# A change to a kernel

A Trainium2 kernel in raw Bass. Each change is traced through the code before it is run; then its result is given, and at the end why.

## The kernel

This version passes the check below. Parts that the changes do not touch are left out, as marked.

~~~python
from contextlib import ExitStack
import concourse.bass as bass
from concourse import mybir
F32 = mybir.dt.float32
F16 = mybir.dt.float16
I16 = mybir.dt.int16
I32 = mybir.dt.int32
U32 = mybir.dt.uint32
ALU = mybir.AluOpType
ACT = mybir.ActivationFunctionType
AX = mybir.AxisListType
P = 128
BATCH = 16
SEQ = 256
HID = 256
NH = 4
DH = HID // NH
FF = 768
HALVES = SEQ // P
KT = HID // P
UNROLL = 4
PAIR = 2
PAIRS = BATCH // PAIR
# ... lines 24 to 26 left out
SCORES = NH * (SEQ + P)
CH = 512
CHUNKS = BATCH * SEQ // CH
FT = FF // P
SLOT = FT * CH
PAIRC = 2 * CH
# ... lines 33 to 38 stand in the diff
NORM_EPS = 1e-6
TINY = 1e-12
W_UNIT = 4096.0
Q_UNIT = 256.0
NEVER = 1.0e30
def bass_xattn_ffn(nc, x, ctx_nat, ctx_t, gate_w, gate_b, norm_scale, w_gate, w_up, w_down, out):
    x1_dram = nc.dram_tensor("x1_spill", (PAIRS, P, PAIR * HALVES * HID), F32, kind="Internal").ap()
    max_dram = nc.dram_tensor("running_max", (BATCH * NH, SEQ), F32, kind="Internal").ap()
    up_dram = nc.dram_tensor("up_spill", (4, P, SLOT), F32, kind="Internal").ap()
    es = ExitStack()
    with es:
        def sb(name, shape, dt=F32):
            return es.enter_context(nc.sbuf_tensor(name, shape, dt))
        def sem(name):
            return es.enter_context(nc.semaphore(name))
        A_TMP = 8 * SLOT
        A_X = 12 * SLOT
        arena = sb("arena", [P, A_X + BATCH * HALVES * HID])
        def at(off, n):
            return arena[:, off:off + n]
        def at_dyn(off, n):
            return arena[:, bass.ds(off, n)]
# ... lines 61 to 67 left out
        wg_parts = wg_area[:, 0:2 * KT * FF].rearrange("p (i k f) -> p i k f", i=2, k=KT)
        wu_parts = sb("wu_parts", [P, 2, KT, FF], F16)
        wd_parts = sb("wd_parts", [P, 2, FT, HID], F16)
        gates = sb("gates", [P, HALVES, BATCH, GC])
        scale_row = sb("scale_row", [P, HID])
        ident = sb("ident", [P, P])
        tri = sb("tri", [P, P])
        ones = sb("ones", [P, P])
# ... lines 76 to 79 left out
        a_nat = sb("a_nat", [P, HALVES, BATCH * NH])
        floor_nat = sb("floor_nat", [P, HALVES, BATCH * NH])
        run_max = sb("run_max", [BATCH * NH, SEQ])
# ... lines 83 to 93 left out
        xmax = sb("xmax", [P, BATCH])
        gmax = sb("gmax", [P, CHUNKS * FP])
        umax = sb("umax", [P, CHUNKS * FP])
        gsmax = sb("gsmax", [P, CHUNKS * FP])
        omax = sb("omax", [P, CHUNKS * FP])
        red = sb("red", [P, 8])
        allmax = sb("allmax", [P, 8])
        sc = sb("sc", [P, 32])
        q_nat = [at(A_TMP + i * 512, 512) for i in range(2)]
# ... lines 103 to 112 stand in the diff
            at(A_TMP + i * P, P).rearrange("p (s b h) -> p s b h", s=HALVES, b=BATCH) for i in range(7)]
        a_row = at(A_TMP + 1024, SEQ)[0:BATCH * NH, :]
        max_bc = [at(A_TMP + i * 1024, 1024).rearrange("p (h s) -> p h s", h=NH) for i in range(2)]
        max_hi = [at(A_TMP + 2048 + i * 512, 512).rearrange("p (h s) -> p h s", h=NH) for i in range(2)]
        decay = [at(A_TMP + 3072 + i * SCORES, SCORES) for i in range(2)]
        head = [at(A_TMP + 6144 + i * 512, 512) for i in range(2)]
        square = at(A_TMP + 7168, 512)
        xn = [at(A_TMP + 7680 + i * 512, 512) for i in range(2)]
        v_aug = [at(A_TMP + 8704 + i * PAIR * HALVES * NH * VC, PAIR * HALVES * NH * VC)
                 .rearrange("p (b s h c) -> p b s h c", b=PAIR, s=HALVES, h=NH) for i in range(2)]
        x_int = [at(A_TMP + i * 512, 512).bitcast(I16) for i in range(2)]
# ... lines 124 to 133 left out
        def col(i):
            return sc[:, i:i + 1]
        psum = es.enter_context(nc.psum_tensor("psum", [P, 8, CH], F32))
        bank = [psum[:, i, :] for i in range(8)]
# ... lines 138 to 141 left out
        consts_loaded = sem("consts_loaded")
        w_loaded = sem("w_loaded")
        consts_set = sem("consts_set")
        tri_zero = sem("tri_zero")
        ident_zero = sem("ident_zero")
        w_step = sem("w_step")
# ... lines 148 to 153 stand in the diff
        w_hi = sem("w_hi")
        w_parts = sem("w_parts")
        stats_raw = sem("stats_raw")
        stats_done = sem("stats_done")
        rstd_eps = sem("rstd_eps")
        rstd_ready = sem("rstd_ready")
# ... lines 160 to 164 left out
        scores_ready = sem("scores_ready")
        scores_evac = sem("scores_evac")
# ... lines 167 to 187 left out
        m_cs = sem("m_cs")
        m_csc = sem("m_csc")
        m_a = sem("m_a")
        m_at = sem("m_at")
        m_ac = sem("m_ac")
# ... lines 193 to 195 left out
        m_add = sem("m_add")
# ... lines 197 to 273 left out
        ctx_loaded = [sem(f"ctx_loaded{i}") for i in range(BATCH // UNROLL)]
# ... lines 275 to 280 left out
        def due(count):
            return not isinstance(count, int) or count > 0
        def apart(eng, count):
            if not isinstance(count, int):
                eng.sem_inc(passed, 1)
        def over_batches(eng, steps, tail=0):
            for b in range(UNROLL):
                steps(b, b)
            with eng.Fori(1, BATCH // UNROLL) as it:
                for u in range(UNROLL):
                    steps(it * UNROLL + u, u)
            for b in range(BATCH, BATCH + tail):
                steps(b, b % UNROLL)
        def lagging(part, lag, b, u):
            n = b - lag
            if isinstance(b, int) and not 0 <= n < BATCH:
                return
            part(n, (u - lag) % UNROLL)
# ... lines 299 to 306 left out
        def x_of(n, half):
            off = A_X + n * (HALVES * HID) + half * HID
            return at(off, HID) if isinstance(n, int) else at_dyn(off, HID)
        def x_batch(n):
            off = A_X + n * (HALVES * HID)
            return at(off, HALVES * HID) if isinstance(n, int) else at_dyn(off, HALVES * HID)
        def ctx_of(n):
            off = A_CTX + n * (KT * SEQ)
# ... lines 315 to 318 left out
        def chunk_xq(c, part, k):
            o = c * (4 * CH) + part * (2 * CH) + k * CH
            return xq[:, o:o + CH] if isinstance(c, int) else xq[:, bass.ds(o, CH)]
        block = es.enter_context(nc.Block())
        @block.sync
        def _(sp):
            sp.dma_start(gate_w_raw[:, :, :].rearrange("p k g -> p (k g)"), gate_w).then_inc(consts_loaded, 16)
            sp.dma_start(gate_bias[:, :], gate_b.partition_broadcast(P)).then_inc(consts_loaded, 16)
            sp.dma_start(scale_row[:, :], norm_scale.partition_broadcast(P)).then_inc(consts_loaded, 16)
            def x_pair(b):
                off = A_X + b * (HALVES * HID)
# ... lines 330 to 340 stand in the diff
            def load_x(g):
                for p in range(UNROLL // PAIR):
                    if due(g * 16):
# ... lines 344 to 349 stand in the diff
                for i in range(PAIR):
# ... lines 351 to 359 stand in the diff
            sp.wait_ge(m_floor, 1)
            def load_max(n, u):
                if due((n - 1) * 2):
                    sp.wait_ge(exp_done, (n - 1) * 2)
                rows = max_dram[n * NH:(n + 1) * NH, :] if isinstance(n, int) else max_dram[bass.ds(n * NH, NH), :]
                sp.dma_start(max_bc[u % 2].rearrange("p h s -> p (h s)"),
                             rows.rearrange("h s -> (h s)").partition_broadcast(P)).then_inc(max_loaded[u % 2], 16)
            def loads3(g):
# ... lines 368 to 374 stand in the diff
                        store_x1(g - 1, u)
            def store_x1(g, u):
                if isinstance(g, int) and g < 0:
                    return
# ... lines 379 to 385 stand in the diff
                store_x1(BATCH // UNROLL - 1, u)
            for c in range(4):
                sp.wait_ge(umax_done, (c + 1) * FP)
                sp.dma_start(up_dram[c, :, :], at((c + 8) * SLOT, SLOT)).then_inc(up_spilled[c], 16)
            for c in range(4):
                sp.wait_ge(up_spilled[c], 16)
            sp.wait_ge(u_psum, CHUNKS * FP)
            for c in range(4):
                if c >= 2:
                    sp.wait_ge(o_first, c - 1)
                    sp.wait_ge(o_rest, (FP - 1) * (c - 1))
                sp.dma_start(at(O_SLOTS[c + 4] * SLOT, SLOT), up_dram[c, :, :]).then_inc(up_back[c], 16)
            sp.wait_ge(omax_done, CHUNKS * FP)
            def store_y(k):
                sp.wait_ge(yo_ready, (k + 1) * 4)
                sp.dma_start(out[ORDER[k], :, :], y_out[k % 2]).then_inc(y_stored[k % 2], 16)
            for k in range(CHUNKS):
                if due((k - 1) * 4):
                    sp.wait_ge(yo_ready, (k - 1) * 4)
                sp.dma_start(x1_in[k % 2], x1_dram[ORDER[k], :, :]).then_inc(x1_back[k % 2], 16)
# ... lines 406 to 408 left out
            for i in range(2):
                sp.wait_ge(y_stored[i], 16 * CHUNKS // 2)
        @block.gpsimd
        def _(pool):
            pool.memset(ident[:, :], 0.0).then_inc(ident_zero, 1)
            pool.memset(tri[:, :], 1.0).then_inc(tri_zero, 1)
# ... lines 415 to 417 left out
            pool.affine_select(out=ident[:, :], in_=ident[:, :], compare_op=ALU.not_equal, fill=1.0, base=0,
                               pattern=[[-1, P]], channel_multiplier=1)
            pool.wait_ge(tri_zero, 1)
            pool.affine_select(out=tri[:, :], in_=tri[:, :], compare_op=ALU.is_ge, fill=0.0, base=0,
                               pattern=[[1, P]], channel_multiplier=-1).then_inc(consts_set, 1)
            def rstd1(n, v):
                s = v % 2
                pool.wait_ge(stats_done, n + 1)
                apart(pool, n + 1)
                pool.tensor_scalar(rstd[:, s, :, :], mean_var[:, s, :, 1:2], LN_EPS, None, ALU.add).then_inc(rstd_eps, 1)
# ... lines 428 to 442 stand in the diff
                loads = (n // UNROLL + 1) * 32 if isinstance(n, int) else v_count(v)
                pool.wait_ge(v_loaded[p], loads)
                apart(pool, loads)
                mean = gates[:, :, n, 2 * NH:GC] if isinstance(n, int) else gates[:, :, bass.ds(n, 1), 2 * NH:GC].rearrange("p s b h -> p s (b h)")
                pool.tensor_copy(v_aug[p][:, v % PAIR, :, :, DH + 1], mean).then_inc(v_ready, 1)
            def masks(n, v):
                s = v % 2
                loads = (n // 2 + 1) * 16 if isinstance(n, int) else max_count(v)
                pool.wait_ge(max_loaded[s], loads)
                apart(pool, loads)
                pool.affine_select(out=max_hi[s], in_=max_bc[s][:, :, P:SEQ], compare_op=ALU.is_ge, fill=NEVER, base=0,
# ... lines 454 to 466 left out
            def residual(n, v):
# ... lines 468 to 471 left out
                pool.tensor_tensor(h2, h2, scale_row[:, :].unsqueeze(1).broadcast_to([P, HALVES, HID]), ALU.mult).then_inc(ys_ready, 1)
                pool.wait_ge(ys_ready, n + 1)
                apart(pool, n + 1)
                pool.tensor_tensor(x_batch(n), x_batch(n), head[s], ALU.add).then_inc(x1_ready, 1)
            def rstd2(n, v):
# ... lines 477 to 479 left out
                pool.tensor_scalar(rstd[:, s, :, :], mean_var[:, s, :, 1:2], LN_EPS, None, ALU.add).then_inc(rstd2_eps, 1)
# ... lines 481 to 497 left out
            def over_partitions(i, local, everywhere):
                pool.wait_ge(local, 1)
                pool.partition_all_reduce(allmax[:, i:i + 1], red[:, i:i + 1], P, bass.bass_isa.ReduceOp.max).then_inc(everywhere, 1)
# ... lines 501 to 509 left out
            def combine_rest(k, gate_slot, up_slot):
                for j in range(1, FP):
                    pool.wait_ge(gsq_rest, k * (FP - 1) + j)
                    apart(pool, k * (FP - 1) + j)
                    pool.wait_ge(uq_ready, k * FP + (j + 1))
                    apart(pool, k * FP + (j + 1))
                    pool.tensor_tensor(int_pair(up_slot, j), int_pair(gate_slot, j), int_pair(up_slot, j), ALU.mult).then_inc(o_rest, 1)
            combine_rest(0, 4, O_SLOTS[0])
            with pool.Fori(1, 4) as k:
                combine_rest(k, k + 4, k + 8)
            for k in range(4, CHUNKS):
                combine_rest(k, k - 4, O_SLOTS[k])
# ... lines 522 to 533 stand in the diff
                    apart(act, (n - 1) * 2)
                act.activation(c_parts[v % 2][:, 0:KT * SEQ], ctx_of(n), ACT.Copy, scale=col(MUL_C)).then_inc(c_hi, 1)
            def query_high(n, v):
                act.wait_ge(q_trans, n + 1)
                apart(act, n + 1)
                if due((n - 1) * 2):
                    act.wait_ge(scores_ready, (n - 1) * 2)
                    apart(act, (n - 1) * 2)
                act.activation(q_parts[v % 2][:, 0:KT * SEQ], bank[v % 2][:, :], ACT.Copy, scale=Q_UNIT).then_inc(q_hi, 1)
            def evac_gates(n, v):
# ... lines 544 to 547 left out
                act.activation(dst, bank[2][:, 0:HALVES * 2 * GW].rearrange("p (s g) -> p s g", s=HALVES), ACT.Copy).then_inc(gates_evac, 1)
            def evac_scores(n, v):
                for key_half in range(HALVES):
                    width = 2 * (SEQ - key_half * P)
                    act.wait_ge(scores_ready, n * 2 + (key_half + 1))
                    apart(act, n * 2 + (key_half + 1))
                    act.activation(scores_of(n, key_half * NH * SEQ, 2 * width).rearrange("p (i n) -> p i n", i=2),
                                   psum[:, 3 + 2 * key_half:5 + 2 * key_half, 0:width], ACT.Copy,
                                   scale=col(FAC_S)).then_inc(scores_evac, 1)
            def step1(b, u):
                lagging(context_high, 1, b, u)
                lagging(query_high, 1, b, u)
                lagging(evac_gates, 2, b, u)
# ... lines 561 to 574 stand in the diff
            def decays_low(n, v):
                s = v % 2
                act.wait_ge(masked, n + 1)
                apart(act, n + 1)
                if due(n - 1):
                    act.wait_ge(pv_done, n - 1)
                    apart(act, n - 1)
                for h in range(NH):
                    last = act.activation(decay[s][:, place(h) * SEQ:(place(h) + 1) * SEQ], max_bc[s][:, h, :], ACT.Exp,
                                          bias=a_col(0, n, h), scale=-1.0)
# ... lines 585 to 598 left out
            def evac_xnt(n, v):
                act.wait_ge(xnt_psum, n + 1)
                apart(act, n + 1)
                act.activation(scores_of(n, 0, 512), bank[4 + v % 2][:, :], ACT.Copy).then_inc(xnt_ready, 1)
# ... lines 603 to 608 left out
            def quant_x(c):
# ... lines 610 to 614 left out
                act.activation(x_int[0].rearrange("p (k b t) -> p b k t", k=KT, b=PAIR),
                               v.rearrange("p (b n) -> p b n", b=PAIR)[:, :, 0:512].rearrange("p b (k t) -> p b k t", k=KT),
                               ACT.Copy, scale=col(INV_X)).then_inc(xi_ready, 1)
            def evac_proj(psum_sem, evac_sem, c, slot):
                for j in range(FP):
                    act.wait_ge(psum_sem, c * FP + (j + 1))
                    apart(act, c * FP + (j + 1))
                    act.activation(slot_pair(slot, j), bank_pair[j], ACT.Copy).then_inc(evac_sem, 1)
# ... lines 623 to 628 left out
            def gate_chain(c, up_slot):
                for j in range(FP):
                    act.activation(int_pair(c, j), slot_pair(c, j), ACT.Copy, scale=col(INV_G)).then_inc(gq_ready, 1)
                    act.wait_ge(u_psum, c * FP + (j + 1))
                    apart(act, c * FP + (j + 1))
                    act.activation(slot_pair(up_slot, j), bank_pair[j], ACT.Copy).then_inc(u_evac, 1)
# ... lines 635 to 639 left out
                    act.activation(sig[j], int_pair(c, j), ACT.Sigmoid, scale=col(SG)).then_inc(sig_ready, 1)
# ... lines 641 to 647 left out
            def quant(k, gate_slot, up_slot):
                for j in range(FP):
                    if j > 0:
                        g = int_pair(gate_slot, j)
                        act.activation(g, g, ACT.Copy, scale=col(INV_GS)).then_inc(gsq_rest, 1)
                    act.activation(int_pair(up_slot, j), slot_pair(up_slot, j), ACT.Copy, scale=col(INV_U)).then_inc(uq_ready, 1)
# ... lines 654 to 661 left out
            for k in range(CHUNKS):
                for j in range(2):
                    if due(2 * k + j - 1):
                        act.wait_ge(op_ready, 2 * k + j - 1)
                        apart(act, 2 * k + j - 1)
                    act.activation(o_int[j], at(O_SLOTS[k] * SLOT + j * SLOT // 2, SLOT // 2).bitcast(I32), ACT.Copy,
                                   scale=col(INV_O)).then_inc(oi_ready, 1)
# ... lines 669 to 686 stand in the diff
                for k in range(KT):
                    for half in range(HALVES):
                        last = pe.transpose(bank[s][:, k * SEQ + half * P:k * SEQ + (half + 1) * P],
                                            q_nat[s][:, half * HID + k * P:half * HID + (k + 1) * P], ident[:, :])
                last.then_inc(q_trans, 1)
            def gates_and_scores(n, v):
                s = v % 2
                ct, qt = (t[s].rearrange("p (i k t) -> p i k t", i=2, k=KT) for t in (c_parts, q_parts))
                if due(n):
# ... lines 696 to 708 left out
                for key_half in range(HALVES):
                    if due((n - 1) * 2 + (key_half + 1)):
                        pe.wait_ge(scores_evac, (n - 1) * 2 + (key_half + 1))
                    width = SEQ - key_half * P
                    for hp in range(NH // 2):
                        for i, (cp, qp) in enumerate(((0, 0), (0, 1), (1, 0))):
                            for odd in range(2):
                                r = DH * odd
                                last = pe.matmul(bank[3 + 2 * key_half + odd][:, hp * width:(hp + 1) * width],
                                                 ct[r:r + DH, cp, hp, key_half * P:(key_half + 1) * P],
                                                 qt[r:r + DH, qp, hp, key_half * P:SEQ], start=(i == 0), stop=(i == 2))
                    last.then_inc(scores_ready, 1)
            def step1(b, u):
                lagging(transposes, 1, b, u)
# ... lines 723 to 728 stand in the diff
            pe.matmul(bank[0][:, 0:C], tri[:, :], lfv[:, 0, :], start=True, stop=True)
            pe.matmul(bank[0][:, C:2 * C], tri[:, :], lfv[:, 1, :], start=True, stop=False)
            pe.matmul(bank[0][:, C:2 * C], ones[:, :], lfv[:, 0, :], start=False, stop=True).then_inc(m_cs, 1)
            pe.wait_ge(m_a, 1)
            for half in range(HALVES):
                last = pe.transpose(bank[1][0:C, half * P:(half + 1) * P], a_nat[:, half, :], ident[:, :])
            last.then_inc(m_at, 1)
            pe.wait_ge(m_scan, 1)
# ... lines 737 to 742 stand in the diff
                    pe.wait_ge(v_ready, n + 1)
                    if due(n - 1):
                        pe.wait_ge(head_ready, n - 1)
                pe.wait_ge(c_ready, 2 * n + (half + 1))
                for h in range(NH):
                    o = bank[2 * s + half][:, h * VC:(h + 1) * VC]
                    last = pe.matmul(o, decay[s][:, place(h) * SEQ + half * P:place(h) * SEQ + (half + 1) * P],
                                     v_aug[v // PAIR][:, v % PAIR, 0, h, :], start=True, stop=(half == 0))
                    if half == 1:
                        last = pe.matmul(o, decay[s][:, NH * SEQ + place(h) * P:NH * SEQ + (place(h) + 1) * P],
                                         v_aug[v // PAIR][:, v % PAIR, 1, h, :], start=False, stop=True)
# ... lines 754 to 785 left out
            pe.wait_ge(w_parts, 9)
            pe.wait_ge(xnt_ready, BATCH)
# ... lines 788 to 814 left out
        def _(dve):
            dve.wait_ge(consts_loaded, 48)
            dve.tensor_reduce(red[:, 6:7], gate_w_raw[:, :, :], AX.XY, ALU.max, apply_absolute_value=True).then_inc(gw_max, 1)
            dve.tensor_copy(gate_w_sum[:, KT:2 * KT, :], gate_w_raw[:, 0:KT, :])
            dve.tensor_tensor(gate_w_sum[:, 0:KT, :], gate_w_raw[:, KT:2 * KT, :], gate_w_raw[:, 2 * KT:3 * KT, :],
                              ALU.add).then_inc(gw_sum, 1)
            dve.memset(gate_w_parts[:, :, :], 0.0).then_inc(gw_zero, 1)
# ... lines 822 to 864 stand in the diff
                dve.tensor_reduce(xmax[:, i:i + 1], at(A_CTX + i * n, n), AX.X, ALU.max, apply_absolute_value=True).then_inc(c_max, 1)
            dve.wait_ge(c_max, BATCH // UNROLL)
            dve.tensor_reduce(red[:, 7:8], xmax[:, 0:BATCH // UNROLL], AX.X, ALU.max).then_inc(gc_rowmax, 1)
            dve.wait_ge(gc_allmax, 1)
            dve.tensor_scalar(sc[:, P2_G:P2_C + 1].bitcast(U32), allmax[:, 6:8].bitcast(U32), 0x7F800000, None,
                              ALU.bitwise_and).then_inc(gate_scale_step, 1)
            dve.wait_ge(gate_scale_step, 1)
            dve.tensor_scalar(sc[:, P2_G:P2_C + 1], sc[:, P2_G:P2_C + 1], 2.0 ** -60, None, ALU.max).then_inc(gate_scale_step, 1)
            dve.wait_ge(gate_scale_step, 2)
            dve.reciprocal(sc[:, MUL_G:MUL_C + 1], sc[:, P2_G:P2_C + 1]).then_inc(gate_scale_step, 1)
            dve.wait_ge(gate_scale_step, 3)
            dve.tensor_scalar(sc[:, MUL_G:MUL_C + 1], sc[:, MUL_G:MUL_C + 1], W_UNIT, None, ALU.mult).then_inc(gate_scale_step, 1)
            dve.tensor_scalar(sc[:, FAC_G:FAC_C + 1], sc[:, P2_G:P2_C + 1], 1.0 / W_UNIT, None, ALU.mult).then_inc(gate_scale_step, 1)
# ... lines 878 to 887 left out
            dve.tensor_tensor(gate_w_parts[:, :, GC:GC + 2 * NH], gate_w_sum[:, :, :], gate_w_parts[:, :, 0:2 * NH],
                              ALU.subtract).then_inc(gw_ready, 1)
            reg = [None]
            def stats(n, v):
                s, p = v % 2, v // PAIR
                dve.wait_ge(x_loaded[p], 16 * (n // UNROLL + 1) if isinstance(n, int) else reg[0] * 16 + 16)
# ... lines 894 to 901 left out
            def norm_q(n, v):
# ... lines 903 to 908 left out
            def query_low(n, v):
                s = v % 2
                dve.wait_ge(q_hi, n + 1)
                dve.scalar_tensor_tensor(q_parts[s][:, KT * SEQ:], bank[s][:, :], Q_UNIT, q_parts[s][:, 0:KT * SEQ],
                                         ALU.mult, ALU.subtract).then_inc(qt_ready, 1)
            def context_low(n, v):
                s = v % 2
                dve.wait_ge(c_hi, n + 1)
                dve.scalar_tensor_tensor(c_parts[s][:, KT * SEQ:], ctx_of(n), col(MUL_C), c_parts[s][:, 0:KT * SEQ],
                                         ALU.mult, ALU.subtract).then_inc(c_lo, 1)
            def step1(b, u):
                lagging(norm_q, 1, b, u)
# ... lines 921 to 933 stand in the diff
            dve.wait_ge(m_gsum, 1)
            gates_flat = gates[:, :, :, :].rearrange("p s b g -> p (s b) g")
            dve.tensor_scalar(gate_sum[:, :, 1, 0:2 * NH], gate_sum[:, :, 1, 0:2 * NH], col(FAC_QG), None, ALU.mult).then_inc(m_gq, 1)
            dve.tensor_scalar(gates_flat[:, :, 2 * NH:GC], gate_sum[:, :, 0, 2 * NH:GC], col(FAC_C), None, ALU.mult)
            dve.wait_ge(m_gq, 1)
            dve.scalar_tensor_tensor(gates_flat[:, :, 0:2 * NH], gate_sum[:, :, 0, 0:2 * NH], col(FAC_CG),
                                     gate_sum[:, :, 1, 0:2 * NH], ALU.mult, ALU.add).then_inc(m_gates, 1)
            dve.wait_ge(m_gates, 1)
            bias_bc = lambda i: gate_bias[:, i * NH:(i + 1) * NH].unsqueeze(1).unsqueeze(1).broadcast_to([P, HALVES, BATCH, NH])
            dve.tensor_tensor(fz, gates[:, :, :, NH:2 * NH], bias_bc(1), ALU.add).then_inc(m_fz, 1)
            dve.wait_ge(m_fz, 1)
            dve.tensor_tensor(csum, gates[:, :, :, 0:NH], bias_bc(0), ALU.add).then_inc(m_ib, 1)
# ... lines 946 to 951 stand in the diff
            dve.wait_ge(m_csc, 1)
            dve.tensor_tensor(a_nat[:, :, :].rearrange("p s c -> p (s c)"), flat(csum), flat(eneg), ALU.subtract).then_inc(m_a, 1)
            dve.wait_ge(m_at, 1)
            dve.tensor_copy(a_row, bank[1][0:BATCH * NH, 0:SEQ]).then_inc(m_ac, 1)
            dve.wait_ge(m_ac, 1)
# ... lines 957 to 962 stand in the diff
                for half in range(HALVES):
                    o = bank[2 * s + half][:, 0:NH * VC].rearrange("p (h c) -> p h c", h=NH)
                    last = dve.tensor_copy(o_cols[:, s, half * NH:(half + 1) * NH, :], o[:, :, DH:VC])
                last.then_inc(cols_ready, 1)
                dve.wait_ge(cols_ready, n + 1)
                if due(n - 1):
                    dve.wait_ge(x1_ready, n - 1)
                for half in range(HALVES):
                    o = bank[2 * s + half][:, 0:NH * VC].rearrange("p (h c) -> p h c", h=NH)
                    mean = o_cols[:, s, half * NH:(half + 1) * NH, 1:2].broadcast_to([P, NH, DH])
# ... lines 973 to 982 left out
                dve.tensor_scalar(floor_w[:, s, :], floor_n[:, s, :], NORM_EPS, LN_EPS ** 0.5, ALU.add, ALU.mult).then_inc(w_ready, 1)
            def products(n, v, half):
                off, size = ((0, NH * SEQ), (NH * SEQ, NH * P))[half]
                part = decay[v % 2][:, off:off + size]
                dve.wait_ge(exp_done, 2 * n + (half + 1))
                dve.tensor_tensor(part, part, scores_of(n, off, size), ALU.mult).then_inc(c_ready, 1)
            def head_variance(n, v):
# ... lines 990 to 993 left out
                dve.tensor_reduce(sumsq[:, s, :], square.rearrange("p (g c) -> p g c", c=DH), AX.X, ALU.add).then_inc(ssq_ready, 1)
                dve.wait_ge(ssq_ready, n + 1)
                dve.scalar_tensor_tensor(head_var[:, s, :], sumsq[:, s, :], 1.0 / DH, floor_w2[:, s, :],
                                         ALU.mult, ALU.add).then_inc(var_ready, 1)
# ... lines 998 to 1023 left out
            def max_xn(n, v):
                dve.wait_ge(xnt_ready, n + 1)
                dst = xmax[:, n:n + 1] if isinstance(n, int) else xmax[:, bass.ds(n, 1)]
                dve.tensor_reduce(dst, scores_of(n, 0, 512), AX.X, ALU.max, apply_absolute_value=True).then_inc(xmax_ready, 1)
# ... lines 1028 to 1037 left out
            def partition_max(i, src, name):
                dve.tensor_reduce(red[:, i:i + 1], src, AX.X, ALU.max).then_inc(name, 1)
            dve.wait_ge(xmax_ready, BATCH)
            partition_max(1, xmax[:, :], red_x)
            dve.wait_ge(all_x, 1)
            dve.tensor_scalar(col(SX), allmax[:, 1:2], 1.0 / QMAX16, TINY, ALU.mult, ALU.max).then_inc(sx0, 1)
            dve.wait_ge(sx0, 1)
            dve.reciprocal(col(INV_X), col(SX)).then_inc(inv_x, 1)
            dve.tensor_tensor(col(CG), col(SX), col(WFAC), ALU.mult).then_inc(sx1, 1)
            dve.wait_ge(sx1, 1)
            dve.wait_ge(x1_stored, 16 * PAIRS)
            def split_x(c):
# ... lines 1050 to 1055 left out
                dve.tensor_tensor(view(1), x_int[0], view(0), ALU.subtract).then_inc(xq_ready, 1)
            def max_proj(evac, table, slot_of, done):
                def f(c):
                    for j in range(FP):
# ... lines 1060 to 1062 left out
                        dve.tensor_reduce(dst, slot_pair(slot_of(c), j), AX.X, ALU.max, apply_absolute_value=True).then_inc(done, 1)
# ... lines 1064 to 1073 left out
            dve.tensor_tensor(col(SG), allmax[:, 2:3], col(CG), ALU.mult).then_inc(g_scale_step, 1)
            dve.wait_ge(g_scale_step, 1)
            dve.tensor_scalar(col(SG), col(SG), 1.0 / QMAX16, TINY, ALU.mult, ALU.max).then_inc(g_scale_step, 1)
            dve.wait_ge(g_scale_step, 2)
            dve.reciprocal(col(INV_G), col(SG)).then_inc(g_scale_step, 1)
# ... lines 1079 to 1081 left out
            def max_gs(c, j):
# ... lines 1083 to 1085 left out
                dve.tensor_reduce(dst, int_pair(c, j), AX.X, ALU.max, apply_absolute_value=True).then_inc(gsmax_done, 1)
            def gate_chain(c, up_slot):
                for j in range(FP):
# ... lines 1089 to 1091 left out
                    dve.tensor_reduce(dst, slot_pair(up_slot, j), AX.X, ALU.max, apply_absolute_value=True).then_inc(umax_done, 1)
# ... lines 1093 to 1106 left out
            dve.tensor_reduce(red[:, 3:4], gsmax[:, :], AX.X, ALU.max).then_inc(red_gs, 1)
            dve.tensor_reduce(red[:, 4:5], umax[:, :], AX.X, ALU.max).then_inc(red_u, 1)
            dve.wait_ge(all_gs, 1)
            dve.tensor_tensor(col(SGS), allmax[:, 3:4], col(SGK), ALU.mult).then_inc(gs_scale_step, 1)
            dve.wait_ge(gs_scale_step, 1)
            dve.tensor_scalar(col(SGS), col(SGS), 1.0 / QMAX16, TINY, ALU.mult, ALU.max).then_inc(gs_scale_step, 1)
            dve.wait_ge(gs_scale_step, 2)
            dve.reciprocal(col(INV_GS), col(SGS)).then_inc(gs_scale_step, 1)
# ... lines 1115 to 1118 left out
            dve.tensor_tensor(col(SU), allmax[:, 4:5], col(CG), ALU.mult).then_inc(u_scale_step, 1)
            dve.wait_ge(u_scale_step, 1)
            dve.tensor_scalar(col(SU), col(SU), 1.0 / QMAX16, TINY, ALU.mult, ALU.max).then_inc(u_scale_step, 1)
            dve.wait_ge(u_scale_step, 2)
            dve.reciprocal(col(CU), col(SU)).then_inc(u_scale_step, 1)
# ... lines 1124 to 1127 left out
            def max_o(k, j, slot):
# ... lines 1129 to 1134 left out
                dve.tensor_reduce(dst, int_pair(slot, j), AX.X, ALU.max, apply_absolute_value=True).then_inc(omax_done, 1)
# ... lines 1136 to 1156 left out
            dve.tensor_tensor(col(SO), allmax[:, 5:6], col(SGU), ALU.mult).then_inc(o_scale_step, 1)
            dve.wait_ge(o_scale_step, 1)
            dve.tensor_scalar(col(SO), col(SO), 1.0 / QMAX16, TINY, ALU.mult, ALU.max).then_inc(o_scale_step, 1)
            dve.wait_ge(o_scale_step, 2)
            dve.reciprocal(col(CO), col(SO)).then_inc(o_scale_step, 1)
            dve.wait_ge(o_scale_step, 3)
            dve.tensor_tensor(col(INV_O), col(CO), col(SGU), ALU.mult).then_inc(inv_o, 1)
            dve.tensor_tensor(col(SO_), col(SO), col(WFAC), ALU.mult).then_inc(co_ready, 1)
            dve.wait_ge(co_ready, 1)
            def split_o(n, v):
                for j in range(2):
# ... lines 1168 to 1170 left out
                    hi, lo = (o_parts[v][:, (i * FT + 3 * j) * CH:(i * FT + 3 * j + 3) * CH] for i in range(2))
                    dve.tensor_copy(hi, o_int[j]).then_inc(o_hi, 1)
                    dve.wait_ge(o_hi, 2 * n + (j + 1))
                    dve.tensor_tensor(lo, o_int[j], hi, ALU.subtract).then_inc(op_ready, 1)
            def finish(n, v, count):
# ... lines 1176 to 1178 left out
                for t in range(4):
                    dve.wait_ge(y_psum, 4 * n + (t + 1))
                    sl = slice(t * HID, (t + 1) * HID)
                    dve.scalar_tensor_tensor(y_out[v][:, sl], bank[t][:, 0:HID], col(SO_), x1_in[v][:, sl],
                                             ALU.mult, ALU.add).then_inc(yo_ready, 1)
# ... lines 1184 to 1221 left out
~~~

## The check

Each version is built for the chip and then run in the instruction-level simulator with its race detector on. The run must end, and the outputs must be finite and agree with the reference within bounds. A version can fail by a data race, a semaphore race, a deadlock, NaN or inf, wrong values, a read of memory that it has not written, or a refusal by the build. The simulator fills memory that was never written with NaN and refuses most reads of bytes that still belong to an earlier tile.

## Change 1, to the kernel above

~~~diff
--- before.py
+++ after.py
@@ -33,6 +33,8 @@
 FP = FT // 2
 BLOCK = 32
 STRIPS = 3 * FF * HID // (P * HID)
+W_PARTS = BATCH - UNROLL
+W_PART = STRIPS * HID // W_PARTS
 QMAX16 = 2.0 ** 15 - 1.0
 QMAX4 = 7.0
 LN_EPS = 1e-5
@@ -103,10 +105,12 @@
         q_parts = [at(A_TMP + 1024 + i * 512, 512).bitcast(F16) for i in range(2)]
         c_parts = [at(A_TMP + 2048 + i * 512, 512).bitcast(F16) for i in range(2)]
         gates_raw = at(A_TMP + 3072, HALVES * BATCH * 2 * GW).rearrange("p (s b g) -> p s b g", s=HALVES, b=BATCH)
-        w_nat = at(A_TMP, STRIPS * HID)
-        w_int = at(A_TMP + STRIPS * HID, STRIPS * HID // 2).bitcast(I16)
-        w_tmp = [at(A_TMP + STRIPS * HID * 3 // 2 + i * 512, 512) for i in range(2)]
-        block_max, block_s, block_inv = [at(A_TMP + 8192 + i * STRIPS * 8, STRIPS * 8) for i in range(3)]
+        w_int = at(A_TMP + 5376, W_PART // 2).bitcast(I16)
+        block_max = at(A_TMP + 5568, STRIPS * HID // BLOCK)
+        block_s, block_inv = [at(A_TMP + 5712 + i * W_PART // BLOCK, W_PART // BLOCK) for i in range(2)]
+        w_tmp = [at(A_TMP + 6144 + i * 512, 512) for i in range(2)]
+        A_W = A_TMP + 7680
+        w_nat = at(A_W, STRIPS * HID)
         gate_sum = at(A_TMP + 4608, HALVES * BATCH * 2 * GC).rearrange("p (b i g) -> p b i g", i=2, g=GC)
         A_CTX = BATCH * (SCORES - KT * SEQ)
         fz, fabs, fexp, fln, lf, csum, eneg = [
@@ -148,6 +152,8 @@
         w_rowmax = sem("w_rowmax")
         w_allmax = sem("w_allmax")
         w_dq = sem("w_dq")
+        w_scale_step = sem("w_scale_step")
+        w_rounded = sem("w_rounded")
         w_fac = sem("w_fac")
         w_tr = sem("w_tr")
         w_sc = sem("w_sc")
@@ -330,11 +336,6 @@
                 return at(off, PAIR * HALVES * HID) if isinstance(b, int) else at_dyn(off, PAIR * HALVES * HID)
             def dram_pair(t, pair):
                 return t[pair, :, :] if isinstance(pair, int) else t[bass.ds(pair, 1), :, :].rearrange("a p n -> (a p) n")
-            for i, w in enumerate((w_gate, w_up)):
-                sp.dma_start(w_nat[:, i * FT * HID:(i + 1) * FT * HID].rearrange("p (s k) -> p s k", k=HID),
-                             w.rearrange("(s p) k -> p s k", p=P)).then_inc(w_loaded, 16)
-            sp.dma_start(w_nat[:, 2 * FT * HID:].rearrange("p (r k) -> p r k", k=FF),
-                         w_down.rearrange("(r p) k -> p r k", p=P)).then_inc(w_loaded, 16)
             for i in range(BATCH // UNROLL):
                 n = UNROLL * KT * SEQ
                 sp.dma_start(at(A_CTX + i * n, n), ctx_t[i, :, :]).then_inc(ctx_loaded[i], 16)
@@ -344,6 +345,11 @@
                         sp.wait_ge(x_loaded[p], g * 16)
                     sp.dma_start(x_pair(g * UNROLL + p * PAIR), dram_pair(x, g * (UNROLL // PAIR) + p)).then_inc(x_loaded[p], 16)
             load_x(0)
+            for i, w in enumerate((w_gate, w_up)):
+                sp.dma_start(w_nat[:, i * FT * HID:(i + 1) * FT * HID].rearrange("p (s k) -> p s k", k=HID),
+                             w.rearrange("(s p) k -> p s k", p=P)).then_inc(w_loaded, 16)
+            sp.dma_start(w_nat[:, 2 * FT * HID:].rearrange("p (r k) -> p r k", k=FF),
+                         w_down.rearrange("(r p) k -> p r k", p=P)).then_inc(w_loaded, 16)
             with sp.Fori(1, BATCH // UNROLL) as g:
                 load_x(g)
             def load_v(pair, p):
@@ -351,9 +357,6 @@
                     sp.dma_start(v_aug[p][:, i, :, :, 0:DH],
                                  dram_pair(ctx_nat, pair)[:, i * HALVES * HID:(i + 1) * HALVES * HID]
                                  .rearrange("p (s h c) -> p s h c", s=HALVES, h=NH)).then_inc(v_loaded[p], 16)
-            sp.wait_ge(w_parts, 9)
-            for p in range(2):
-                load_v(p, p)
             sp.wait_ge(m_scan, 1)
             sp.dma_start(max_dram, run_max[:, :]).then_inc(m_max_stored, 16)
             sp.wait_ge(m_max_stored, 16)
@@ -368,7 +371,7 @@
                 for u in range(UNROLL):
                     n = g * UNROLL + u
                     load_max(n, u)
-                    if u % PAIR == 0 and not isinstance(g, int):
+                    if u % PAIR == 0:
                         sp.wait_ge(pv_done, n - 2)
                         load_v(g * (UNROLL // PAIR) + u // PAIR, u // PAIR)
                     if u % PAIR == 1:
@@ -379,7 +382,13 @@
                 n = g * UNROLL + u
                 sp.wait_ge(x1_ready, n + 1)
                 sp.dma_start(dram_pair(x1_dram, g * (UNROLL // PAIR) + u // PAIR), x_pair(n - 1)).then_inc(x1_stored, 16)
-            loads3(0)
+            for u in range(2):
+                load_max(u, u)
+            sp.wait_ge(w_parts, 9)
+            for p in range(2):
+                load_v(p, p)
+            for u in range(2, UNROLL):
+                load_max(u, u)
             with sp.Fori(1, BATCH // UNROLL) as g:
                 loads3(g)
             for u in range(1, UNROLL, PAIR):
@@ -428,15 +437,15 @@
                 pool.wait_ge(rstd_eps, n + 1)
                 apart(pool, n + 1)
                 pool.tensor_tensor(rstd[:, s, :, 0], rstd[:, s, :, 0], minus_half[:, 0:HALVES], ALU.pow).then_inc(rstd_ready, 1)
-            pool.wait_ge(w_rowmax, 1)
-            pool.partition_all_reduce(allmax[:, 0:1], red[:, 0:1], P, bass.bass_isa.ReduceOp.max).then_inc(w_allmax, 1)
             pool.wait_ge(gw_max, 1)
             pool.wait_ge(gc_rowmax, 1)
             pool.partition_all_reduce(allmax[:, 6:8], red[:, 6:8], P, bass.bass_isa.ReduceOp.max).then_inc(gc_allmax, 1)
+            over_batches(pool, lambda b, u: lagging(rstd1, 0, b, u), 0)
+            pool.wait_ge(w_rowmax, 1)
+            pool.partition_all_reduce(allmax[:, 0:1], red[:, 0:1], P, bass.bass_isa.ReduceOp.max).then_inc(w_allmax, 1)
             pool.wait_ge(w_parts, 9)
             for i in range(2):
                 pool.memset(v_aug[i][:, :, :, :, DH:DH + 1], 1.0)
-            over_batches(pool, lambda b, u: lagging(rstd1, 0, b, u), 0)
             pool.wait_ge(m_floor, 1)
             def v_means(n, v):
                 p = v // PAIR
@@ -522,12 +531,6 @@
             over_partitions(5, red_o, all_o)
         @block.scalar
         def _(act):
-            act.wait_ge(w_fac, 1)
-            for r in range(9):
-                act.wait_ge(w_tr, r + 1)
-                if due(r - 1):
-                    act.wait_ge(w_parts, r - 1)
-                act.activation(w_tmp[r % 2], bank[7 - 7 * (r % 2)][:, :], ACT.Copy, scale=col(WMUL)).then_inc(w_sc, 1)
             def context_high(n, v):
                 if due((n - 1) * 2):
                     act.wait_ge(scores_ready, (n - 1) * 2)
@@ -561,14 +564,24 @@
                 lagging(evac_scores, 2, b, u)
             act.wait_ge(gc_fac2, 1)
             over_batches(act, step1, 2)
+            def scale_weights(r):
+                act.wait_ge(w_tr, r + 1)
+                if due(r - 1):
+                    act.wait_ge(w_parts, r - 1)
+                act.activation(w_tmp[r % 2], bank[6 + r % 2][:, :], ACT.Copy, scale=col(WMUL)).then_inc(w_sc, 1)
             act.wait_ge(m_fz, 1)
             act.activation(fabs, fz, ACT.Abs).then_inc(m_abs, 1)
             act.wait_ge(m_abs, 1)
             act.activation(fexp, fabs, ACT.Exp, scale=-1.0).then_inc(m_exp, 1)
             act.wait_ge(m_exp, 1)
             act.activation(fln, fexp, ACT.Ln, bias=1.0).then_inc(m_ln, 1)
+            act.wait_ge(w_fac, 1)
+            for r in range(2):
+                scale_weights(r)
             act.wait_ge(m_add, 1)
             act.activation(floor_nat[:, :, :], eneg.rearrange("p s b h -> p s (b h)"), ACT.Exp, scale=-1.0).then_inc(m_floor, 1)
+            for r in range(2, 9):
+                scale_weights(r)
             def a_col(half, n, h):
                 return a_nat[:, half, n * NH + h:n * NH + h + 1] if isinstance(n, int) else \
                     a_nat[:, half, bass.ds(n * NH + h, 1)]
@@ -669,18 +682,6 @@
         @block.tensor
         def _(pe):
             pe.wait_ge(consts_set, 1)
-            pe.wait_ge(w_dq, 1)
-            for r in range(9):
-                if due(r - 1):
-                    pe.wait_ge(w_sc, r - 1)
-                for i in range(2):
-                    for j in range(2):
-                        if r < 6:
-                            src = w_nat[:, ((r // 3) * 6 + 2 * (r % 3) + j) * HID + i * P:][:, 0:P]
-                        else:
-                            src = w_nat[:, 12 * HID + j * FF + (2 * (r - 6) + i) * P:][:, 0:P]
-                        last = pe.transpose(bank[7 - 7 * (r % 2)][:, (2 * i + j) * P:(2 * i + j + 1) * P], src, ident[:, :])
-                last.then_inc(w_tr, 1)
             def transposes(n, v):
                 s = v % 2
                 pe.wait_ge(q_ready, n + 1)
@@ -723,6 +724,20 @@
                 lagging(gates_and_scores, 2, b, u)
             pe.wait_ge(gw_ready, 1)
             over_batches(pe, step1, 2)
+            def transpose_weights(r):
+                if due(r - 1):
+                    pe.wait_ge(w_sc, r - 1)
+                for i in range(2):
+                    for j in range(2):
+                        if r < 6:
+                            src = w_nat[:, ((r // 3) * 6 + 2 * (r % 3) + j) * HID + i * P:][:, 0:P]
+                        else:
+                            src = w_nat[:, 12 * HID + j * FF + (2 * (r - 6) + i) * P:][:, 0:P]
+                        last = pe.transpose(bank[6 + r % 2][:, (2 * i + j) * P:(2 * i + j + 1) * P], src, ident[:, :])
+                last.then_inc(w_tr, 1)
+            pe.wait_ge(w_dq, W_PARTS)
+            for r in range(2):
+                transpose_weights(r)
             pe.wait_ge(m_lf, 1)
             lfv = lf.rearrange("p s b h -> p s (b h)")
             C = BATCH * NH
@@ -737,6 +752,8 @@
             for half in range(HALVES):
                 last = pe.transpose(bank[2][:, half * C:(half + 1) * C], run_max[:, half * P:(half + 1) * P], ident[0:C, 0:C])
             last.then_inc(m_mt, 1)
+            for r in range(2, 9):
+                transpose_weights(r)
             def weighted_sum(n, v, half):
                 s = v % 2
                 if half == 0:
@@ -822,43 +839,6 @@
             dve.wait_ge(gw_zero, 1)
             for h in range(NH):
                 dve.memset(gate_w_parts[(h % 2) * DH:(h % 2 + 1) * DH, h // 2, 2 * NH + h:2 * NH + h + 1], 1.0 / DH)
-            dve.wait_ge(w_loaded, 48)
-            w3 = w_nat.rearrange("p (b k) -> p b k", k=BLOCK)
-            dve.tensor_reduce(block_max[:, :], w3, AX.X, ALU.max, apply_absolute_value=True).then_inc(w_step, 1)
-            dve.wait_ge(w_step, 1)
-            dve.tensor_reduce(red[:, 0:1], block_max[:, :], AX.X, ALU.max).then_inc(w_rowmax, 1)
-            dve.tensor_scalar(block_s[:, :], block_max[:, :], 1.0 / QMAX4, TINY, ALU.mult, ALU.max).then_inc(w_step, 1)
-            dve.wait_ge(w_step, 2)
-            dve.reciprocal(block_inv[:, :], block_s[:, :]).then_inc(w_step, 1)
-            dve.wait_ge(w_step, 3)
-            s_bc = block_s[:, :].unsqueeze(2).broadcast_to([P, STRIPS * 8, BLOCK])
-            wi3 = w_int.rearrange("p (b k) -> p b k", k=BLOCK)
-            inv_bc = block_inv[:, :].unsqueeze(2).broadcast_to([P, STRIPS * 8, BLOCK])
-            dve.tensor_tensor(w3, w3, inv_bc, ALU.mult).then_inc(w_step, 1)
-            dve.wait_ge(w_step, 4)
-            dve.tensor_copy(w_int, w_nat).then_inc(w_step, 1)
-            dve.wait_ge(w_step, 5)
-            dve.tensor_tensor(w3, wi3, s_bc, ALU.mult).then_inc(w_dq, 1)
-            dve.wait_ge(w_allmax, 1)
-            dve.tensor_scalar(sc[:, WP2:WP2 + 1].bitcast(U32), allmax[:, 0:1].bitcast(U32), 0x7F800000, None, ALU.bitwise_and).then_inc(w_step, 1)
-            dve.wait_ge(w_step, 6)
-            dve.tensor_scalar(col(WP2), col(WP2), 2.0 ** -100, None, ALU.max).then_inc(w_step, 1)
-            dve.wait_ge(w_step, 7)
-            dve.reciprocal(col(CO), col(WP2)).then_inc(w_step, 1)
-            dve.wait_ge(w_step, 8)
-            dve.tensor_scalar(col(WMUL), col(CO), W_UNIT, None, ALU.mult)
-            dve.tensor_scalar(col(WFAC), col(WP2), 1.0 / W_UNIT, None, ALU.mult).then_inc(w_fac, 1)
-            for r in range(9):
-                dve.wait_ge(w_sc, r + 1)
-                t4 = w_tmp[r % 2].rearrange("p (i n) -> p i n", i=2)
-                if r < 6:
-                    w = (wg_parts, wu_parts)[r // 3]
-                    hi, lo = (w[:, i, :, 2 * (r % 3) * P:(2 * (r % 3) + 2) * P] for i in range(2))
-                else:
-                    hi, lo = (wd_parts[:, i, 2 * (r - 6):2 * (r - 6) + 2, :] for i in range(2))
-                dve.tensor_copy(hi, t4).then_inc(w_hi, 1)
-                dve.wait_ge(w_hi, r + 1)
-                dve.tensor_tensor(lo, t4, hi, ALU.subtract).then_inc(w_parts, 1)
             for i in range(BATCH // UNROLL):
                 n = UNROLL * KT * SEQ
                 dve.wait_ge(ctx_loaded[i], 16)
@@ -921,13 +901,65 @@
                 lagging(stats, 0, b, u)
                 lagging(context_low, 1, b, u)
                 lagging(query_low, 1, b, u)
+            def part_of(t, off, size):
+                return at_dyn(off + t * size, size)
+            def blocks(t):
+                return t.rearrange("p (b k) -> p b k", k=BLOCK)
+            def of_blocks(t):
+                return t.unsqueeze(2).broadcast_to([P, W_PART // BLOCK, BLOCK])
+            def block_scales(t):
+                bm = part_of(t, A_TMP + 5568, W_PART // BLOCK)
+                dve.wait_ge(w_step, t * 4 + 1)
+                dve.tensor_scalar(block_s, bm, 1.0 / QMAX4, TINY, ALU.mult, ALU.max).then_inc(w_step, 1)
+            def step_with_weights(b, u):
+                t = b - UNROLL
+                w = part_of(t, A_W, W_PART)
+                lagging(norm_q, 1, b, u)
+                dve.tensor_reduce(part_of(t, A_TMP + 5568, W_PART // BLOCK), blocks(w), AX.X, ALU.max,
+                                  apply_absolute_value=True).then_inc(w_step, 1)
+                lagging(stats, 0, b, u)
+                block_scales(t)
+                lagging(context_low, 1, b, u)
+                dve.wait_ge(w_step, t * 4 + 2)
+                dve.reciprocal(block_inv, block_s).then_inc(w_step, 1)
+                lagging(query_low, 1, b, u)
+                dve.wait_ge(w_step, t * 4 + 3)
+                dve.tensor_tensor(blocks(w), blocks(w), of_blocks(block_inv), ALU.mult).then_inc(w_step, 1)
+                dve.wait_ge(w_step, t * 4 + 4)
+                apart(dve, t * 4 + 4)
+                dve.tensor_copy(w_int, w).then_inc(w_rounded, 1)
+                dve.wait_ge(w_rounded, t + 1)
+                dve.tensor_tensor(blocks(w), blocks(w_int), of_blocks(block_s), ALU.mult).then_inc(w_dq, 1)
             for b in range(UNROLL):
                 step1(b, b)
+            dve.wait_ge(w_loaded, 48)
             with dve.Fori(1, BATCH // UNROLL) as it:
                 reg[0] = it
                 for u in range(UNROLL):
-                    step1(it * UNROLL + u, u)
+                    step_with_weights(it * UNROLL + u, u)
+            dve.wait_ge(w_dq, W_PARTS)
+            dve.tensor_reduce(red[:, 0:1], block_max, AX.X, ALU.max).then_inc(w_rowmax, 1)
             step1(BATCH, 0)
+            dve.wait_ge(w_allmax, 1)
+            dve.tensor_scalar(sc[:, WP2:WP2 + 1].bitcast(U32), allmax[:, 0:1].bitcast(U32), 0x7F800000, None, ALU.bitwise_and).then_inc(w_scale_step, 1)
+            dve.wait_ge(w_scale_step, 1)
+            dve.tensor_scalar(col(WP2), col(WP2), 2.0 ** -100, None, ALU.max).then_inc(w_scale_step, 1)
+            dve.wait_ge(w_scale_step, 2)
+            dve.reciprocal(col(CO), col(WP2)).then_inc(w_scale_step, 1)
+            dve.wait_ge(w_scale_step, 3)
+            dve.tensor_scalar(col(WMUL), col(CO), W_UNIT, None, ALU.mult)
+            dve.tensor_scalar(col(WFAC), col(WP2), 1.0 / W_UNIT, None, ALU.mult).then_inc(w_fac, 1)
+            def split_weights(r):
+                dve.wait_ge(w_sc, r + 1)
+                t4 = w_tmp[r % 2].rearrange("p (i n) -> p i n", i=2)
+                if r < 6:
+                    w = (wg_parts, wu_parts)[r // 3]
+                    hi, lo = (w[:, i, :, 2 * (r % 3) * P:(2 * (r % 3) + 2) * P] for i in range(2))
+                else:
+                    hi, lo = (wd_parts[:, i, 2 * (r - 6):2 * (r - 6) + 2, :] for i in range(2))
+                dve.tensor_copy(hi, t4).then_inc(w_hi, 1)
+                dve.wait_ge(w_hi, r + 1)
+                dve.tensor_tensor(lo, t4, hi, ALU.subtract).then_inc(w_parts, 1)
             dve.wait_ge(gates_evac, BATCH)
             raw = gates_raw.rearrange("p s b (i j g) -> p (s b) i j g", i=2, j=2)
             dve.tensor_tensor(gate_sum[:, :, :, :], raw[:, :, :, 0, :], raw[:, :, :, 1, :], ALU.add).then_inc(m_gsum, 1)
@@ -946,6 +978,7 @@
             dve.wait_ge(m_ln, 1)
             flat = lambda t: t.rearrange("p s b h -> p (s b h)")
             dve.scalar_tensor_tensor(flat(lf), flat(fz), 0.0, flat(fln), ALU.min, ALU.subtract).then_inc(m_lf, 1)
+            split_weights(0)
             dve.wait_ge(m_cs, 1)
             dve.wait_ge(m_ib, 1)
             dve.tensor_copy(flat(eneg), bank[0][:, 0:P]).then_inc(m_csc, 1)
@@ -957,6 +990,8 @@
             dve.tensor_tensor_scan(run_max[:, :], a_row, a_row, -3.0e38, ALU.max, ALU.max).then_inc(m_scan, 1)
             dve.wait_ge(m_mt, 1)
             dve.tensor_tensor(flat(eneg), flat(eneg), bank[2][:, 0:P], ALU.add).then_inc(m_add, 1)
+            for r in range(1, 9):
+                split_weights(r)
             def head_center(n, v):
                 s = v % 2
                 dve.wait_ge(pv_done, n + 1)
~~~

### Trace

1. The diff, in order.
 - Constants: W_PARTS = 16 - 4 = 12 and W_PART = 18*256/12 = 384.
 - Arena: `w_int`, `block_max`, `block_s`, `block_inv`, `w_tmp` and `w_nat` get new offsets.
 - New semaphores `w_scale_step` and `w_rounded`.
 - SP: weight DMAs move after `load_x(0)`; `load_v` for the first pairs moves after two `load_max` calls; `loads3(0)` is spelled out.
 - Pool: rstd1 loop moves before `w_rowmax`.
 - ACT: weight scaling moves after step 1, reading `bank[6 + r % 2]` instead of banks 7 and 0.
 - PE: weight transposes move after step 1, writing banks 6 and 7.
 - DVE: dequantization is split into 12 parts inside the step 1 loop; scale computation and `split_weights` follow.

2. Arena offsets relative to A_TMP (12288 columns up to A_X). `w_int` is 5376..5568, `block_max` is 5568..5712, `block_s` and `block_inv` are 5712..5736, `w_tmp` is 6144..7168, and `w_nat` is 7680..12288, ending exactly at A_X. Step 1 uses `q_nat` 0..1024, `q_parts` 1024..2048, `c_parts` 2048..3072 and `gates_raw` from 3072. The gate rearrange gives 4*GC = 48 columns per half and batch, so it ends at 4608. `gate_sum` ends at 4608 + 768 = 5376. Nothing in step 1 overlaps the weight buffers, and the contexts end at 16384 + 8192 = 24576 = A_TMP.

3. Does phase 3 overwrite live weight data? `decay` (3072..6144) is written by ACT after `scale_weights(8)`, which waits `w_tr` 9, after all `w_dq`. `block_max` is read before `w_fac`. `head` covers `w_tmp`, and DVE reaches it after the ninth split. `v_aug` (8704..10816) lies in `w_nat`; both SP and Pool execute `wait_ge(w_parts, 9)` before writing it. `max_bc` at 0..2048 is loaded after `m_floor`, past the last read of `eneg`. These overlaps close.

4. DVE parts: t = b - 4, so the first trips (it=1) give t = 0..3, the middle 4..7, the last 8..11; 12*384 = 4608. Each part adds 4 to `w_step`, with waits at 4t+1, 4t+2, 4t+3 and 4t+4: for t=11 these are 45, 46, 47, 48. The chain reduce, scale, reciprocal, multiply, round, multiply back has a wait at each read after write. `w_rounded` waits t+1, last 12. `w_dq` ends at 12. The row maximum reads `block_max`, filled with 12*12 = 144 columns of original magnitudes. `block_s` and `w_int` are rewritten by part t+1 after part t's read on the same engine; part t+1 first waits for `w_step` 4(t+1)+1, posted by its reduce, which VectorE issues after that read, so the wait covers the read.

5. Is there a cycle? Pool finishes rstd1 without any weight semaphore, so DVE's `norm_q(15)` is served. DVE posts `w_rowmax` before it and then waits `w_allmax`, which Pool supplies next. ACT posts `m_ln`, waits `w_fac` (already posted on DVE's path) and scales r=0,1. PE supplies `w_tr` 1 and 2 before waiting `m_lf`. DVE posts `m_lf`, then splits r=0 on `w_sc` 1. Then `m_cs`, `m_a`, `m_at`, `m_scan`, `m_mt`, `m_add` and `m_floor` proceed. For r=2 PE needs `w_sc` 1, ACT needs `w_parts` 1: both met. For r=8 they need 7: met in turn. No cycle.

6. SP: `load_max(0)`, `load_max(1)`, the two `load_v` calls, `load_max(2)`, `load_max(3)` keep the per-semaphore order. For u=2 the wait is `exp_done` 2. The later `if u % PAIR == 0` only drops a condition true in the loop anyway. The weights arrive under `w_loaded` 48, awaited by DVE before its first read of `w_nat`.

7. PSUM. Who else uses banks 6 and 7? Scores go to `bank[3 + 2 * key_half + odd]`: banks 3 and 4 for key_half 0, banks 5 and 6 for key_half 1. ACT reads them by `psum[:, 3 + 2 * key_half:5 + 2 * key_half, 0:width]`; for key_half 1 this is banks 5 and 6, columns 0..256. So bank 6, new to the weight path, is a scores bank. In the old code the weight path used 7 and 0.

8. Question: is the last score evacuation ordered before the first weight transpose? PE's `over_batches(pe, step1, 2)` ends with b=17, running `gates_and_scores(15)`. Its key_half 1 waits `scores_evac` (15-1)*2+2 = 30, which covers batch 14 only, writes banks 5 and 6, and posts `scores_ready` 32. PE next executes `pe.wait_ge(w_dq, W_PARTS)` and `transpose_weights(0)`. In that call `due(-1)` is false, so there is no `w_sc` wait. The four transposes write `bank[6]` columns 0..512.

9. Could `w_dq` 12 imply the evacuation? The twelfth comes from DVE at b=15, after `query_low(14)` and `context_low(14)`, before even `norm_q(15)` in `step1(BATCH, 0)`. It depends on nothing from batch 15's scores. ACT runs `evac_scores(15)` at its own b=17, waiting `scores_ready` 31 and 32, then posting `scores_evac` 31 and 32. PE waits neither. The left-out lines inside `gates_and_scores` precede the matmuls that post 32, so they cannot wait for a read which itself awaits 32.

10. Consequence: as soon as `scores_ready` reaches 32, ACT may read bank 6 while PE, whose `w_dq` wait has long been met, transposes into the same bank and columns. ACT first waits for and reads banks 3 and 4, so its bank 6 read trails further. The Trainium skill (PSUM — Partial Sum Buffer) states that a TensorE write and a ScalarE read on one bank and quadrant at once collide in hardware; no arbitration holds the write back. The read of batch 15's scores is unordered with the overwrite.

11. Remaining bank checks: r=1 uses bank 7, which neither the scores, `weighted_sum` (0..3) nor `evac_xnt` (4, 5) touches. r=2 returns to bank 6 after `w_sc` 1, and ACT's FIFO puts `evac_scores(15)` before that. Only r=0 is exposed.

12. Weighing: arena, counts and progress close. The bank 6 overlap stands on every schedule, since no semaphore path links `scores_evac` 32 to the first transpose. It could also spoil batch 15's values, but the race detector should meet the unordered accesses first. Forecast: a data race on PSUM bank 6 between PE's `transpose_weights(0)` and ACT's `evac_scores(15)`.

Verdict before the run: it fails with a data race (chance of passing: 4 in 100).

### Result

The version failed with a data race.

~~~text
PsumBankConflict: PSUM bank conflict (core 0): Activation READ(psum) and the earlier PE WRITE(psum) both use PSUM bank 6, partitions 0-31, and nothing orders them: the earlier instruction is PE instruction #708 and engine Activation is only synchronized with PE instructions through #704.
Prior Instruction I-2277 :  PE Matmult out=[dt.float32@psum_set+3456:[[4096, 128], [1, 128]]] in=[dt.float32@ident_set:[[128, 128], [1, 128]], dt.float32@arena_set+32640:[[45056, 128], [1, 128]]] start_tensor_calc=True stop_tensor_calc=True is_transpose=True tile_size=(128, 128) tile_position=(0, 0)  update:S[w_tr]++1
Current Instruction I-1062 : ACT Activation wait:S[scores_ready]>=32 out=[dt.float32@arena_set+24064:[[45056, 128], [1, 512]]] in=[dt.float32@psum_set+2560:[[4096, 128], [512, 2], [1, 256]], 0, dt.float32@sc_set+27:[[32, 128], [1, 1]], 0] func=ActivationFunctionType.Copy  update:S[scores_evac]++1
~~~

## Trying a fix

Steps 8 to 10 found it: PE I-2277 at psum_set+3456 is the fourth transpose of `transpose_weights(0)` in bank 6; ACT I-1062, waiting `scores_ready` 32, reads banks 5 and 6. PE must wait for `scores_evac` 32 first; bank 6 is then free for every r.

~~~diff
--- before.py
+++ after.py
@@ -737,4 +737,5 @@
                 last.then_inc(w_tr, 1)
             pe.wait_ge(w_dq, W_PARTS)
+            pe.wait_ge(scores_evac, 2 * BATCH)
             for r in range(2):
                 transpose_weights(r)
~~~

`evac_scores` posts two increments for each of 16 batches, so 32 is reached only after batch 15's read of bank 6. ACT reaches it inside step 1, before `m_fz` or `w_fac`, and needs only `scores_ready` 32, which PE has already issued; no cycle arises. Later transposes follow by PE order. The remaining risk is a second conflict in the moved weight path or arena, hidden so far, though the printed overlaps and counts close. Chance of passing: 88 in 100.

The patched version passed the check.

The run confirms that the wait for `scores_evac` 32 ends the conflict, and that in the simulator neither a second fault nor a deadlock stood behind it; the patched version was not run on a chip. The patch cures the fault. It gives up the overlap of round 0's transposes with batch 15's score evacuation. Starting the rounds in bank 7 would, by that bank's printed uses, leave only round 1 to wait for it; that was not run.

## Why change 1 failed

The rule is the message's: two engines that use one PSUM bank in the same 32-partition quadrant need an order between them. In the kernel before the change the weights used banks 7 and 0 ahead of step 1, and DVE's step 1 came after its ninth split, so no score was in flight.

On a chip the results would be at risk whenever the two overlap: the PSUM page says nothing arbitrates a TensorE write against a ScalarE read on one bank and quadrant, and colliding reads mostly return wrong data. Not run on a chip.

The trace in hindsight. The forecast was right. Steps 8 and 9 decided it: the last wait is `scores_evac` 30, and the twelfth `w_dq` comes before batch 15's scores. Step 2 took GC and the width of `gates_raw` from unprinted constants; the next offsets, 4608 and 5376, agree with it. Step 11's statement about bank 7 covers printed uses only. The patched version's pass supports steps 2 to 6 on layout and progress in the simulator, since it leaves those lines alone. It does not test step 11's claim that only round 0 is exposed, because the added wait stands before every round; that claim rests on the printed order of ACT and on `w_sc` 1.

To carry over. When PSUM work is moved to follow a pipelined loop, list the banks of the loop's last iteration and check that the moved access to a shared bank is ordered after the evacuation of that iteration, by a wait of its own or through another semaphore; here the loop's own wait reached only the one before.
